# A change to a kernel

A Trainium2 kernel in raw Bass. Each change is traced through the code before it is run; then its result is given, and at the end why.

## The inputs

From the reference program:

~~~python
kernel_name = 'mk_seq_preln_d2_jaxref_r8_b5bab5'
~~~

The reference program's inputs, by name, type and shape:

~~~text
L0_attn_seq: float32 [2, 1024, 128]
L0_attn_ln_g: float32 [128]
L0_attn_ln_b: float32 [128]
L0_attn_in_proj_w: float32 [512, 128]
L0_attn_conv_w: float32 [256, 4]
L0_attn_conv_b: float32 [256]
L0_attn_x_proj_w: float32 [40, 256]
L0_attn_dt_proj_w: float32 [256, 8]
L0_attn_dt_proj_b: float32 [256]
L0_attn_A_log: float32 [256, 16]
L0_attn_D: float32 [256]
L0_attn_out_proj_w: float32 [128, 256]
L0_attn_res_scale: float32 []
L0_ffn_gate_W: float32 [128, 8]
L0_ffn_gate_b: float32 [8]
L0_ffn_W1: float32 [8, 128, 256]
L0_ffn_b1: float32 [8, 256]
L0_ffn_W2: float32 [8, 256, 128]
L0_ffn_b2: float32 [8, 128]
L0_ffn_ln_gamma: float32 [128]
L0_ffn_ln_beta: float32 [128]
L1_attn_Wq: float32 [6, 128, 128]
L1_attn_Wk: float32 [6, 128, 128]
L1_attn_bq: float32 [6, 128]
L1_attn_bk: float32 [6, 128]
L1_attn_ln1_w: float32 [6, 128]
L1_attn_ln1_b: float32 [6, 128]
L1_attn_ln2_w: float32 [6, 128]
L1_attn_ln2_b: float32 [6, 128]
L1_attn_ln3_w: float32 [6, 128]
L1_attn_ln3_b: float32 [6, 128]
L1_attn_W1: float32 [6, 512, 128]
L1_attn_b1: float32 [6, 512]
L1_attn_W2: float32 [6, 128, 512]
L1_attn_b2: float32 [6, 128]
L1_ffn_w_gate: float32 [352, 128]
L1_ffn_w_up: float32 [352, 128]
L1_ffn_w_down: float32 [128, 352]
~~~

## The kernel

This version passes the check below. Parts that the changes do not touch are left out, as marked.

~~~python
from contextlib import ExitStack
import concourse.bass as bass
from concourse import mybir
F32 = mybir.dt.float32
BF16 = mybir.dt.bfloat16
ALU = mybir.AluOpType
ACT = mybir.ActivationFunctionType
AX = mybir.AxisListType
T, D, NT = 2048, 128, 16
B, L, RT = 2, 1024, 8
NL, NHEAD, DH = 6, 16, 8
EPS = 1e-5
ISD = float(1.0 / (8.0 ** 0.5))
# ... lines 14 to 20 stand in the diff
                15: "z0", 16: "z1", 17: "xpbc xpdt", 20: "btp dtp0", 21: "dtp1", 28: "utp0", 29: "utp1"},
         "ACT": {6: "xt", 17: "silu0 silu1 silu2 silu3", 20: "hi dr", 22: "mid bt", 23: "abs0", 24: "abs1 exp", 27: "ln",
                 30: "ut0 ut1"},
         "DVE": {-4: "bn", -3: "var", 0: "xn", 18: "rest", 20: "low", 22: "one", 25: "sum"},
         "POOL": {-3: "pow", 3: "res", 26: "u0", 27: "u1"}}
DONE = {"PE": {14: "outp"}, "ACT": {}, "DVE": {2: "y2", 4: "yz0", 5: "yz1", 14: "x1"}, "POOL": {}}
GATES0 = {"PE": {106: "etr", 108: "egate", 116: "eot"},
          "ACT": {108: "etr", 113: "eexp", 120: "eot"},
          "DVE": {100: "bn0", 103: "n0", 109: "gl", 112: "top"},
          "POOL": {100: "pow0"}}
def side(engine, p):
    out = []
    for k in range(CHUNKS):
        out += [(k, x) for x in DONE[engine].get(p - 32 * (k + 1), "").split()]
        if k:
            out += [(k, x) for x in READY[engine].get(p - 32 * (k - 1), "").split()]
# ... lines 37 to 45 left out
def spare_banks():
    order = in_order("PE", 0) + [x for p in range(-4, CSTEPS + 32) for x in side("PE", p)]
    uses = [(k, x) for k, x in order if x in SPARE]
    table = {}
    for m, (k, x) in enumerate(uses):
        wait = None
# ... lines 52 to 55 left out
        table[x, k] = (6 + m % 2, wait)
    return table
FIRST, SECOND, UNITS = (0, 8, 32, 40), (16, 24, 48, 56), 64
# ... lines 59 to 76 left out
def norms():
    order = [(0, 0)] + [(int(x[2]), j) for p in range(UNITS + 20) for j, x in beside("DVE", p) if x[:2] == "bn"]
# ... lines 79 to 85 left out
def seventh_bank():
    table, last = {}, None
    for p in range(UNITS + 20):
        for j, x in beside("PE", p):
            if x in EXPERTS:
                table[x, j] = last
                name, per, add = EXPERTS[x]
                last = (name, per * j + add)
    return table
TILES = NL * B * RT
BLOCKS = 2 * TILES
PAIRS = BLOCKS * 4
N = 2 * PAIRS
HALF_N = TILES // 4
BLOCK_DUE = {"PE": {},
             "ACT": {(3, "b"): "evac"},
             "DVE": {(5, "m"): "turn"},
             "POOL": {(3, "f"): "rel0 rel1"}}
TILE_DUE = {"PE": {(5, "h"): "attend0 attend1", (6, "g"): "attend2 attend3"},
            "ACT": {},
            "DVE": {(7, "m"): "add1 bn0"},
            "POOL": {}}
HALF_DUE = {"PE": {(17, "h"): "h2t", (18, "h"): "ff1_00 ff1_01", (19, "g"): "ff1_10 ff1_11",
# ... lines 109 to 111 left out
            "ACT": {(18, "b"): "h2c", (19, "b"): "re0", (20, "a"): "re1", (21, "b"): "re2", (24, "a"): "re3",
                (40, "a"): "pjc", (41, "b"): "pjo0", (42, "a"): "pjo1"},
            "DVE": {(11, "e"): "bn10 bn11", (12, "m"): "bn12 bn13", (29, "e"): "add2", (30, "e"): "bn20 bn21 bn22",
                (31, "m"): "bn23"},
            "POOL": {(7, "f"): "pv0", (8, "f"): "pw0", (9, "f"): "ln00 ln01 ln02 ln03 ln04 ln05 ln06",
# ... lines 117 to 126 stand in the diff
        for p in HALF_DUE[engine].get((step - 32 * half - 31, place), "").split():
# ... lines 128 to 135 stand in the diff
        for p in TILE_DUE[engine].get((step - 8 * tile - 7, place), "").split():
            out.append((tile, p))
    for block in range(max(0, step // 4 - 2), min(BLOCKS, step // 4 + 1)):
        for p in BLOCK_DUE[engine].get((step - 4 * block - 3, place), "").split():
            out.append((block, p))
    return out
EMPTIED = {"attend0": ("add1", 1, 1), "h2t": ("h2c", 1, 1), "ff1_00": ("relu", 4, 1), "ff1_10": ("relu", 4, 2),
           "ff1_20": ("relu", 4, 3), "ff1_30": ("relu", 4, 4), "ff2_0": ("add2", 1, 1), "pjt": ("pjc", 1, 5),
           "pjq00": ("pjo", 2, 9), "pjq10": ("pjo", 2, 10)}
def emptied_before():
    table, last = {}, None
    pieces = [(j - 4, x) for u in range(UNITS + 20) for j, x in beside("PE", u)]
    for n, p in pieces + [x for q in range(STEPS) for place in "gh" for x in due("PE", q, place)]:
        if p in EMPTIED:
            table[p, n] = last
            name, per, add = EMPTIED[p]
            last = (name, per * n + add)
# ... lines 153 to 159 left out
class Chain:
    def __init__(self, e, sem):
        self.e, self.sem, self.n = e, sem, 0
    def then(self, inst):
        inst.then_inc(self.sem, 1)
        self.n += 1
        self.e.wait_ge(self.sem, self.n)
def build(nc, io):
    ctx = ExitStack()
    with ctx:
        s = Sems(nc, ctx)
        V, A_, G, PE_ = nc.vector, nc.scalar, nc.gpsimd, nc.tensor
        def sbuf(c, name, shape, dt=F32):
            return c.enter_context(nc.sbuf_tensor(name, shape, dt))
        bank = [ctx.enter_context(nc.psum_tensor(f"bank{i}", [128, 1024], F32)) for i in range(4)]
        def pb(i):
            return bank[i // 2][:, (i % 2) * 512:(i % 2) * 512 + 512]
        X = sbuf(ctx, "X", [128, NT, D])
        ident = sbuf(ctx, "ident", [128, 128])
        tiny = sbuf(ctx, "tiny", [128, 16])
        mhalf = sbuf(ctx, "mhalf", [128, 16])
# ... lines 181 to 213 left out
        BANKS = spare_banks()
        def ln_mem(c, tag, n):
            return [sbuf(c, tag + "_st", [128, n, 6]), sbuf(c, tag + "_mv", [128, n, 2]),
                    *[sbuf(c, tag + x, [128, n]) for x in ("_va", "_rs", "_nb")]]
        LN = {}
        pa.close()
        pk, pn, pm = ExitStack(), ExitStack(), ExitStack()
        QS = sbuf(pk, "QS", [128, 2, NHEAD, 512], BF16)
        KS = sbuf(pk, "KS", [128, 2, NHEAD, L], BF16)
        H = sbuf(pn, "H", [128, 3, RT, 129])
# ... lines 224 to 239 left out
        R = sbuf(pm, "R", [128, NT, D])
        RTr = sbuf(pm, "RTr", [128, T])
        OT = sbuf(pm, "OT", [16, 512])
        EN = [ln_mem(pm, f"en{i}", NT) for i in range(3)]
# ... lines 244 to 257 left out
        ZA = sbuf(pt, "ZA", [128, 2, 4, 128])
        HB = sbuf(pt, "HB", [128, 4, 128])
# ... lines 260 to 267 left out
        spare = QS[:, 0, :, :].rearrange("p h t -> p (h t)").bitcast(F32)
        wg, wd = spare[:, 0:768].rearrange("p (n d) -> p n d", n=6), spare[:, 768:1120]
        wT, wdT = spare[:, 1120:1888].rearrange("p (n d) -> p n d", n=2), spare[:, 1888:2272].rearrange("p (n d) -> p n d", n=3)
        wa_, wc_, ws_, wr_ = spare[:, 2272:3040], spare[:, 3040:3808], spare[:, 3808:3856], spare[:, 3856:3904]
        wo = {"wqk": 0, "w1": 256, "w2": 768, "ln": 1280, "bqk": 1280 + 896, "b1": 1280 + 898}
        pt.close()
        pn.close()
        def rel_of(r0):
# ... lines 276 to 295 stand in the diff
        def next_h(half):
            l, b, hf, u = unit(half)
            return H[:, (u + 2) % 3, 4 * hf:4 * hf + 4, 0:128]
        def w_(name, a=0, n=None):
# ... lines 300 to 307 stand in the diff
            return pb(BANKS[p, j][0]) if scan else pb(6)
        def toks(k):
            return slice(k * CH, k * CH + CH)
        def side_pe(e, k, p):
            o = None
            if (p, k) in BANKS:
                at, wait = BANKS[p, k]
                o = pb(at)
# ... lines 316 to 318 left out
            if p == "trx":
                e.wait_ge(s["xn"], 5 * k + 4)
                for t in range(4):
                    inst = PE_.transpose(o[:, t * 128:t * 128 + 128], XNA[:, t, :], ident[:, :])
                inst.then_inc(s["trx"], 1)
            elif p[:4] == "conv":
                c, j = divmod(int(p[4]), 4)
                o = pb(BANKS[f"conv{4 * c}", k][0])
                if c + j == 0:
                    e.wait_ge(s["xt"], k + 1)
                    e.wait_ge(s["wx"], 4)
                    e.wait_ge(s["mhalf"], 2)
# ... lines 331 to 333 left out
            elif p[0] == "z":
                c = int(p[1])
                PE_.matmul(o, w_("in_proj", 256 + c * 128, 128), XT[:, b, 3 + h * CH:3 + h * CH + CH], start=True, stop=True).then_inc(s["zproj"], 1)
# ... lines 337 to 367 left out
        def scan_pe(e):
# ... lines 369 to 382 left out
            def spread(g):
                k, st_ = divmod(g, 16)
# ... lines 385 to 407 left out
        def fence_pe(e, k):
            e.wait_ge(s["fence_act"], k)
            e.wait_ge(s["fence_dve"], k)
            e.wait_ge(s["fence_pool"], k)
            PE_.matmul(bank[3][0:1, 1023:1024], ident[:, 0:1], ident[:, 0:1], start=True, stop=True).then_inc(s["fence_pe"], 1)
            e.wait_ge(s["fence_pe"], k)
# ... lines 414 to 519 left out
        def attention_pe(e):
            e.wait_ge(s["mask"], 4)
            def scores(x):
                group, hq = divmod(x, 4)
                half, r0 = group // 16, group % 16 * 32
# ... lines 525 to 530 left out
                if x >= 3:
                    e.wait_ge(s["exp"], x - 2)
# ... lines 533 to 537 left out
            def weigh(x):
# ... lines 539 to 541 left out
                if x % 8 == 0 and block:
                    e.wait_ge(s["evac"], block)
                for k in range(4):
                    inst = PE_.matmul(pb(6)[32 * k:32 * k + 32, 256 * grp:256 * grp + 256], dg[:, x // 2 % 3, x % 2, :],
# ... lines 546 to 549 left out
            for q in range(STEPS):
                old = 0 <= q - 2 < PAIRS
                if 2 * q + 3 < N:
                    scores(2 * q + 3)
                for n, p in due("PE", q, "g"):
                    post_pe(e, n, p)
                if old:
# ... lines 557 to 632 stand in the diff
            if p == "xt":
                e.wait_ge(s["trx"], k + 1)
                A_.activation(XT[:, b, 3 + h * CH:3 + h * CH + CH], pb(BANKS["trx", k][0]), ACT.Identity, bias=c_("ln_b"),
                              scale=c_("ln_g")).then_inc(s["xt"], 1)
            elif p[:4] == "silu":
                c = int(p[4]) % 2
                if int(p[4]) < 2:
                    e.wait_ge(s["conv"], 2 * k + c + 1)
                    A_.activation(XS[:, c, toks(k)], pb(BANKS[f"conv{4 * c}", k][0]), ACT.Silu, bias=c_("conv_b", c, 1)).then_inc(s["silu"], 1)
                else:
                    e.wait_ge(s["zproj"], 2 * k + c + 1)
                    A_.activation(Z[:, c, toks(k)], pb(BANKS[f"z{c}", k][0]), ACT.Silu).then_inc(s["silu"], 1)
            elif p == "hi":
                e.wait_ge(s["xproj"], 2 * k + 1)
                A_.activation(BC3[0:96, toks(k)], pb(BANKS["xpbc", k][0])[0:96, :], ACT.Copy).then_inc(s["bc_hi"], 1)
            elif p == "dr":
# ... lines 649 to 651 left out
                A_.activation(DR[:, :], pb(BANKS["xpdt", k][0])[0:8, :], ACT.Copy).then_inc(s["dr"], 1)
            elif p == "mid":
# ... lines 654 to 656 left out
                A_.activation(MB[:, :], rest[:, :], ACT.Copy).then_inc(s["bc_mid"], 1)
            elif p == "bt":
                e.wait_ge(s["btp"], k + 1)
                A_.activation(BT[:, par, :, :], pb(BANKS["btp", k][0])[:, 0:64].rearrange("p (t n) -> p t n", t=4), ACT.Copy).then_inc(s["bt"], 1)
            elif p[:3] == "abs":
# ... lines 662 to 667 left out
                A_.activation(E1[:, c, :], o, ACT.Abs, bias=c_("dt_b", c, 1)).then_inc(s["dt_abs"], 1)
            elif p == "exp":
                e.wait_ge(s["dt_abs"], 2 * k + 2)
                A_.activation(E1[:, :, :], E1[:, :, :], ACT.Exp, scale=-1.0).then_inc(s["dt_exp"], 1)
            elif p == "ln":
                e.wait_ge(s["dt_one"], k + 1)
                A_.activation(E2[:, :, :], E2[:, :, :], ACT.Ln).then_inc(s["dt_ln"], 1)
# ... lines 675 to 679 left out
        def scan_act(e):
# ... lines 681 to 686 left out
            for p in range(-4, CSTEPS + 32):
                if 0 <= p < CSTEPS:
                    g, c = divmod(p, 2)
                    k, st_ = divmod(g, 16)
# ... lines 691 to 707 left out
        def fence_act(e, k):
            A_.activation(tiny[0:1, 1:2], tiny[0:1, 0:1], ACT.Copy).then_inc(s["fence_act"], 1)
            e.wait_ge(s["fence_act"], k)
            e.wait_ge(s["fence_pe"], k)
# ... lines 712 to 746 left out
        def post_act(e, n, p):
# ... lines 748 to 754 left out
            elif p == "h2c":
                e.wait_ge(s["h2t"], n + 1)
                A_.activation(hT[:, :], o, ACT.Copy).then_inc(s["h2c"], 1)
            elif p[:2] == "re":
                fc = int(p[2])
                e.wait_ge(s["ff1"], 8 * n + 2 * fc + 2)
                if fc == 0:
                    e.wait_ge(s["pq_store"], 16 * min(4 + n, HALF_N))
                    if n:
                        e.wait_ge(s["ff2"], 8 * n)
                A_.activation(fT[:, fc, :], o, ACT.Relu, bias=wl(l, "b1", fc, 1)).then_inc(s["relu"], 1)
            elif p == "pjc":
                e.wait_ge(s["pjt"], n + 5)
                A_.activation(hT[:, :], o, ACT.Copy).then_inc(s["pjc"], 1)
            elif p in ("pjo0", "pjo1"):
                i = int(p[3])
                bq = bqs[:, (l + 1) % 2:(l + 1) % 2 + 1]
                if n % 4 == 0 and i == 0:
                    e.wait_ge(s[f"ld_wl{(l + 1) % 2}"], 16 * ((l + 1) // 2 + 1))
                    A_.activation(bq, wl(l + 1, "bqk", 0, 1), ACT.Copy, scale=ISD).then_inc(s["bq"], 1)
                    e.wait_ge(s["bq"], l + 2)
                e.wait_ge(s["pjq"], 4 * n + 2 * i + 18)
                if i == 0 and n > -4:
                    e.wait_ge(s["split"], 16 * n + 64)
                if i == 0:
                    A_.activation(QF[:, 0, :], o, ACT.Identity, bias=bq, scale=ISD).then_inc(s["pjo"], 1)
                else:
                    A_.activation(QF[:, 1, :], o, ACT.Identity, bias=wl(l + 1, "bqk", 1, 1)).then_inc(s["pjo"], 1)
        def attention_act(e):
            def soft(x):
# ... lines 785 to 790 left out
                A_.activation(E[:, x % NE, :], bank[x % 3][:, :], ACT.Exp, bias=NM[:, x % 4:x % 4 + 1],
                              accum_out=ZS[:, pair % 4, j:j + 1]).then_inc(s["exp"], 1)
            for q in range(STEPS):
                for j, place in enumerate("ab"):
                    if q < PAIRS:
# ... lines 796 to 864 stand in the diff
                e.wait_ge(s[f"ld_x{k}"], 16)
                for i in range(4 * k, 4 * k + 4):
                    V.bn_stats(xst[:, i, :], X[:, i, :]).then_inc(s["xbn"], 1)
            elif p == "var":
                e.wait_ge(s["xbn"], 10 * k + 4)
                for i in range(4 * k, 4 * k + 4):
                    V.bn_aggr(xmv[:, i, :], xst[:, i, :]).then_inc(s["xbn"], 1)
                e.wait_ge(s["xbn"], 10 * k + 8)
                V.tensor_scalar(xva[:, k, 0, :], xmv[:, r, 1], EPS, None, ALU.add).then_inc(s["xbn"], 1)
                V.tensor_scalar(xva[:, k, 1, :], xmv[:, r, 1], 1.0 + EPS, EPS * EPS, ALU.mult, ALU.add).then_inc(s["xbn"], 1)
            elif p == "xn":
# ... lines 876 to 878 left out
                for t in range(4):
                    V.tensor_scalar(XNA[:, t, :], X[:, 4 * k + t, :], xmv[:, 4 * k + t, 0:1], xrs[:, k, 1, t:t + 1],
                                    ALU.subtract, ALU.mult).then_inc(s["xn"], 1)
                V.scalar_tensor_tensor(xnb[:, r], xmv[:, r, 0], -1.0, xrs[:, k, 0, :], ALU.mult, ALU.mult).then_inc(s["xn"], 1)
            elif p == "rest":
                e.wait_ge(s["bc_hi"], k + 1)
                V.tensor_tensor(rest[:, :], pb(BANKS["xpbc", k][0])[0:96, :], BC3[0:96, toks(k)], ALU.subtract).then_inc(s["bc_rest"], 1)
            elif p == "low":
                e.wait_ge(s["bc_mid"], k + 1)
                V.tensor_copy(BC3[32:64, toks(k)], MB[32:64, :])
                V.tensor_tensor(BC3[64:96, toks(k)], rest[64:96, :], MB[64:96, :], ALU.subtract).then_inc(s["bc_low"], 1)
            elif p == "one":
                e.wait_ge(s["dt_exp"], k + 1)
                own.then(V.tensor_scalar(E2[:, :, :], E1[:, :, :], 1.0, None, ALU.add))
                V.scalar_tensor_tensor(E1[:, :, :], E2[:, :, :], 1.0, E1[:, :, :], ALU.subtract, ALU.subtract).then_inc(s["dt_one"], 1)
# ... lines 894 to 898 left out
            elif p == "y2":
                for c in range(2):
                    e.wait_ge(s["y"], 32 * k + 30 + c + 1)
                    V.scalar_tensor_tensor(XS[:, c, toks(k)], XS[:, c, toks(k)], c_("D", c, 1), pb(c), ALU.mult, ALU.add).then_inc(s["y2"], 1)
# ... lines 903 to 949 left out
        def fence_dve(e, k):
            V.memset(tiny[0:1, 4:5], 0.0).then_inc(s["fence_dve"], 1)
            e.wait_ge(s["fence_dve"], k)
            e.wait_ge(s["fence_pe"], k)
        def expert_dve(e, own, j, p, scan=False):
            r = tiles(j)
            if p[:2] == "bn":
                k = int(p[2])
                m = NORM[k, j]
                st_, mv, va, rs, nb = EN[k]
                src = X if k != 1 else R
# ... lines 961 to 973 left out
            elif p in ("n0", "n1", "n2"):
                k = int(p[1])
                st_, mv, va, rs, nb = EN[k]
# ... lines 977 to 979 left out
                for i in range(4 * j, 4 * j + 4):
                    dst = H[:, j // 2, i % 8, 0:128] if k == 2 else R[:, i, :]
                    src = R if k == 1 else X
# ... lines 983 to 1050 left out
        def post_dve(e, n, p):
# ... lines 1052 to 1065 left out
            elif p == "bn0":
                a, r = n // 4 % 2, n % 4
                e.wait_ge(s["add1"], n + 1)
                V.bn_stats(st[:, a, 0, r, :], ZA[:, a, r, :]).then_inc(s["tbn0"], 1)
            elif p == "add2":
                e.wait_ge(s["ff2"], 8 * n + 8)
                e.wait_ge(s["h2b"], 4 * n + 4)
                V.tensor_tensor(HB[:, :, :], pb(7).rearrange("p (n d) -> p n d", n=4), ZA[:, n % 2, :, :], ALU.add).then_inc(s["add2"], 1)
            else:
                k, a, t = int(p[2]), n % 2, int(p[3])
                src = (ZA[:, a], ZA[:, a], HB)[k]
                if k == 1:
                    e.wait_ge(s["tln"], 12 * n + 1 + t)
# ... lines 1079 to 1085 stand in the diff
            own.then(V.tensor_scalar(sc, sc, 1.0 / 6.0, 1e-12, ALU.mult, ALU.max))
            own.then(V.reciprocal(rs, sc))
            own.then(V.tensor_scalar(rs, rs, 1.0 - 2.0 ** -22, None, ALU.mult))
# ... lines 1089 to 1096 stand in the diff
                    return
                e.wait_ge(s["scores"], x + 1)
                if x >= 4:
                    e.wait_ge(s["exp"], x - 3)
                V.tensor_reduce(NM[:, x % 4:x % 4 + 1], bank[x % 3][:, :], AX.X, ALU.max, negate=True).then_inc(s["rowmax"], 1)
            rowmax(0)
            for q in range(STEPS):
                rowmax(2 * q + 1)
                if 0 <= q - 1 < PAIRS:
                    pair = q - 1
                    e.wait_ge(s["exp"], 2 * pair + 2)
                    if pair >= 4:
                        e.wait_ge(s["diag"], pair - 3)
                    V.reciprocal(RZ[:, pair % 4, :], ZS[:, pair % 4, :]).then_inc(s["rz"], 1)
# ... lines 1111 to 1150 stand in the diff
            fence_dve(e, 1)
# ... lines 1152 to 1165 stand in the diff
                G.tensor_tensor(xrs[:, k, :, :].rearrange("p a n -> p (a n)"), xva[:, k, :, :].rearrange("p a n -> p (a n)"), mhalf[:, 0:8],
                                ALU.pow).then_inc(s["xrs"], 1)
                e.wait_ge(s["xrs"], 2 * k + 1)
                G.tensor_scalar(xr1[:, 4 * k:4 * k + 4], xrs[:, k, 0, :], 1.0, 1.0, ALU.mult, ALU.add).then_inc(s["xrs"], 1)
            elif p == "res":
                e.wait_ge(s["xn"], 5 * k + 5)
                e.wait_ge(s["xrs"], 2 * k + 2)
                for i in range(4 * k, 4 * k + 4):
                    G.tensor_scalar(X[:, i, :], X[:, i, :], xr1[:, i:i + 1], xnb[:, i:i + 1], ALU.mult, ALU.add).then_inc(s["seq_res"], 1)
# ... lines 1175 to 1181 left out
        def scan_pool(e):
            G.memset(mhalf[:, :], -0.5).then_inc(s["mhalf"], 1)
            e.wait_ge(s["mhalf"], 1)
            e.wait_ge(s["tiny"], 1)
            G.memset(XT[:, :, 0:3], 0.0).then_inc(s["mhalf"], 1)
# ... lines 1187 to 1209 left out
        def fence_pool(e, k):
            G.memset(tiny[0:1, 5:6], 0.0).then_inc(s["fence_pool"], 1)
            e.wait_ge(s["fence_pool"], k)
            e.wait_ge(s["fence_pe"], k)
# ... lines 1214 to 1240 left out
        def post_pool(e, n, p):
            l, b, hf, u = unit(n)
            a = n % 2
            if p[:2] == "pv":
# ... lines 1245 to 1249 left out
                x, y, done = st[:, a, k, :, :], smp[:, a, k, :, :], 24 * n + 8 * k
# ... lines 1251 to 1268 left out
            elif p[:3] == "rel":
                grp = int(p[3])
                e.wait_ge(s["evac"], n + 1)
                y = acc[:, n % 2, 256 * grp:256 * grp + 256].rearrange("p (i c) -> p i c", i=8)
                G.tensor_tensor(y, y, rel_of(n % 16 * 64 + 32 * grp), ALU.mult).then_inc(s["rel"], 1)
            elif p[:2] == "ln":
                k, h, j = int(p[2]), int(p[3]) // 4, int(p[3]) % 4
                src, dst = (ZA[:, a], ZA[:, a], HB)[k], (ZA[:, a], HB, next_h(n))[k]
                two = dst[:, 2 * h:2 * h + 2, :]
                if j < 2:
# ... lines 1279 to 1281 left out
                    G.tensor_scalar(dst[:, t, :], src[:, t, :], smp[:, a, k, t, 1:2], smp[:, a, k, t, 3:4], ALU.mult, ALU.add).then_inc(s["tnorm"], 1)
# ... lines 1283 to 1293 left out
            elif p[:2] == "sp":
                i, t = divmod(int(p[2:4]), 4)
                w = slice(128 * t, 128 * t + 128)
# ... lines 1297 to 1300 left out
                if i:
                    e.wait_ge(s["split"], 16 * n + 64 + 4 * i - 3 + t)
                if i == 0:
                    G.tensor_scalar(PQ[:, 0:2, w], QF[:, :, w], 1.0, 0.0, ALU.mult, ALU.add).then_inc(s["split"], 1)
                elif i == 1:
                    G.tensor_tensor(QF[:, :, w], QF[:, :, w], PQ[:, 0:2, w], ALU.subtract).then_inc(s["split"], 1)
                elif i == 2:
                    G.tensor_scalar(PQ[:, 2:4, w], QF[:, :, w], 1.0, 0.0, ALU.mult, ALU.add).then_inc(s["split"], 1)
                else:
                    G.tensor_tensor(PQ[:, 4:6, w], QF[:, :, w], PQ[:, 2:4, w], ALU.subtract).then_inc(s["split"], 1)
            elif p == "fin":
# ... lines 1312 to 1323 stand in the diff
                e.wait_ge(s["rz"], pair + 1)
                if pair >= 3:
                    e.wait_ge(s["weigh"], 2 * pair - 4)
                G.tensor_tensor(dg[:, pair % 3, :, :], mask[:, :].unsqueeze(1).to_broadcast([128, 2, 32]),
                                RZ[:, pair % 4, :].unsqueeze(2).to_broadcast([128, 2, 32]), ALU.mult).then_inc(s["diag"], 1)
            for q in range(STEPS):
                if 0 <= q - 1 < PAIRS:
# ... lines 1331 to 1358 stand in the diff
        def stack_k(e, n):
            l, b, hf, u = unit(n)
            e.wait_ge(s["pq_store"], 16 * (n + 1))
            e.wait_ge(s["zrows"], 2)
            if l:
                e.wait_ge(s["scores"], 128 * (u - 1))
            for i in range(3):
                for j in range(3):
                    r0 = i * 24 + j * 8
                    e.dma_start(KS[r0:r0 + 8, b, :, hf * 512:hf * 512 + 512],
# ... lines 1369 to 1380 left out
        def store_qk(e, n):
            l, b, hf, u = unit(n)
            e.wait_ge(s["split"], 16 * n + 16)
# ... lines 1384 to 1387 left out
        def attention_sp(e):
# ... lines 1389 to 1397 left out
            e.wait_ge(s["scores"], 64 * (HALF_N - 1))
            e.dma_start(wg, io["f_gu"].rearrange("(n p) d -> p n d", p=128)).then_inc(s["ld_f"], 16)
            e.dma_start(wd, io["f_down"]).then_inc(s["ld_f"], 16)
        def sync(e):
            def load_x(k):
                e.dma_start(X[:, 4 * k:4 * k + 4, :], io["x"][k * CH:k * CH + CH, :].rearrange("(n p) d -> p n d", p=128)).then_inc(s[f"ld_x{k}"], 16)
            load_x(0)
            e.dma_start(cst[:, :], io["cst"]).then_inc(s["ld_cst"], 16)
            e.dma_start(ident[:, :], io["ident"]).then_inc(s["ld_id"], 16)
# ... lines 1407 to 1416 left out
            fence_sp(e, 1)
# ... lines 1418 to 1420 left out
                stack_k(e, n)
                if n == 0:
                    stack_q(e, 0)
            fence_sp(e, 2)
# ... lines 1425 to 1431 stand in the diff
                            X[:, GT * j:GT * j + GT, :]).then_inc(s["store"], 16)
            e.wait_ge(s["store"], 16 * NG)
        block = ctx.enter_context(nc.Block())
        block.tensor(tensor)
# ... lines 1436 to 1439 left out
def kernel(**inputs):
# ... lines 1441 to 1445 left out
    def cols(parts):
        at, where, arrs = 0, {}, []
# ... lines 1448 to 1491 left out
    gu = np.zeros((2, 384, 128), f32)
# ... lines 1493 to 1511 left out
~~~

## The check

Each version is built for the chip and then run in the instruction-level simulator with its race detector on. The run must end, and the outputs must be finite and agree with the reference within bounds. A version can fail by a data race, a semaphore race, a deadlock, NaN or inf, wrong values, a read of memory that it has not written, or a refusal by the build. The simulator fills memory that was never written with NaN and refuses most reads of bytes that still belong to an earlier tile.

## Change 1, to the kernel above

~~~diff
--- before.py
+++ after.py
@@ -14,7 +14,6 @@
 WCOLS = 256 + 512 + 512 + 7 * 128 + 6
 NE = 8
 I_, NBL, GT = 352, 22, 2
-LNQ = {"ln5": 0}
 CH, CHUNKS, NH = 512, 4, 6
 CSTEPS = 32 * CHUNKS
 READY = {"PE": {3: "trx", 6: "conv0", 7: "conv1", 8: "conv2", 9: "conv3", 10: "conv4", 11: "conv5", 12: "conv6", 13: "conv7",
@@ -117,10 +116,32 @@
                 (10, "d"): "ln07", (12, "d"): "pv1", (13, "f"): "pw1", (14, "d"): "ln10", (14, "f"): "ln11 ln12",
                 (15, "f"): "ln13", (16, "f"): "ln14 ln15 ln16 ln17", (17, "f"): "hb0", (18, "f"): "hb1",
                 (31, "d"): "pv2", (33, "d"): "pw2", (35, "f"): "ln20", (36, "d"): "ln21", (36, "f"): "ln22",
-                (37, "d"): "ln23", (37, "f"): "ln24", (38, "d"): "ln25", (38, "f"): "ln26", (39, "d"): "ln27",
+                (37, "d"): "ln23", (37, "f"): "ln24", (38, "d"): "ln25", (38, "f"): "ln26", (39, "d"): "ln27", (39, "f"): "fin",
                 (42, "d"): "sp00 sp01", (42, "f"): "sp02 sp03 sp04", (43, "d"): "sp05", (43, "f"): "sp06 sp07",
                 (44, "d"): "sp08 sp09", (44, "f"): "sp10 sp11 sp12 sp13", (46, "d"): "sp14", (47, "d"): "sp15"}}
-STEPS = PAIRS + 50
+STEPS = PAIRS + 70
+LAST = {"PE": {(13, "g"): "wt", (18, "h"): "tq0", (21, "g"): "gu0", (22, "h"): "tq1", (28, "g"): "gu1", (28, "h"): "ht0",
+               (29, "h"): "dn0", (30, "g"): "gu2", (30, "h"): "ht1", (31, "g"): "tq2", (31, "h"): "dn1",
+               (32, "g"): "gu3", (32, "h"): "ht2", (33, "g"): "tq3", (33, "h"): "dn2", (40, "g"): "gu4",
+               (40, "h"): "ht3 dn3", (42, "g"): "gu5", (42, "h"): "ht4 dn4", (44, "g"): "gu6", (44, "h"): "ht5 dn5",
+               (46, "g"): "gu7", (46, "h"): "ht6 dn6", (48, "h"): "ht7 dn7"},
+        "ACT": {(3, "a"): "nx0", (3, "b"): "nx1", (14, "a"): "wt", (19, "a"): "xq0", (22, "a"): "si0 xq1", (24, "b"): "nx2",
+                (28, "a"): "si1", (28, "b"): "hc0", (30, "a"): "si2", (30, "b"): "hc1", (31, "a"): "xq2",
+                (32, "a"): "si3", (32, "b"): "hc2", (33, "a"): "nx3 xq3", (40, "a"): "si4", (40, "b"): "hc3",
+                (42, "a"): "si5", (42, "b"): "hc4", (44, "a"): "si6", (44, "b"): "hc5", (46, "a"): "si7", (46, "b"): "hc6",
+                (48, "b"): "hc7"},
+        "DVE": {(0, "e"): "ls0 ls1", (7, "m"): "wq0 wq1", (12, "m"): "qt0 ls2", (14, "m"): "qt1", (20, "m"): "sw0 qh0",
+                (31, "m"): "sw1 qh1 rd0", (31, "e"): "qt2", (32, "m"): "sw2 ls3 qh2 rd1", (33, "m"): "qt3", (34, "m"): "sw3 qh3 rd2",
+                (40, "m"): "sw4 qh4 rd3", (42, "m"): "sw5 qh5 rd4", (44, "m"): "sw6 qh6 rd5", (46, "m"): "sw7 qh7 rd6",
+                (48, "m"): "rd7"},
+        "POOL": {(3, "d"): "pr0 pr1", (10, "d"): "wr0 wr1", (18, "d"): "rq0 pr2", (19, "d"): "rq1", (22, "d"): "rh0",
+                 (39, "d"): "rh1 rq2 pr3 rh2 rq3 rh3 rh4 rh5 rh6 rh7"}}
+def last(engine, step, place):
+    return LAST[engine].get((step - PAIRS, place), "").split()
+def quant_order():
+    order = [x for at in LAST["DVE"] for x in LAST["DVE"][at].split() if x[:2] in ("qt", "qh")]
+    assert order == [x.replace("rq", "qt").replace("rh", "qh") for at in LAST["POOL"] for x in LAST["POOL"][at].split() if x[:2] in ("rq", "rh")]
+    return {x: i for i, x in enumerate(order)}
 def due(engine, step, place):
     out = []
     for half in range(max(-2, step // 32 - 3), min(HALF_N, step // 32 + 1)):
@@ -128,8 +149,9 @@
             if p[:2] in ("pj", "sp"):
                 if half < HALF_N - 4:
                     out.append((half, p))
-                elif p == "sp00":
-                    out.append((half, "fin"))
+            elif p == "fin":
+                if half >= HALF_N - 4:
+                    out.append((half, p))
             elif half >= 0:
                 out.append((half, p))
     for tile in range(max(0, step // 8 - 2), min(TILES, step // 8 + 1)):
@@ -276,20 +298,20 @@
             return bass.AP(rel[:, :].tensor, 992 - r0, [[1920, 128], [128, 8], [1, 32]])
         def wl(l, name, a, n):
             return WL[l % 2][:, wo[name] + a:wo[name] + a + n]
-        pf = ExitStack()
-        XN = sbuf(pf, "XF", [128, NT, D])
-        XQ = sbuf(pf, "XQ", [128, NT, D])
-        XQT = sbuf(pf, "XQT", [128, T])
-        QA = sbuf(pf, "QA", [128, 2, T])
-        QP = sbuf(pf, "QP", [128, 2, T])
-        QC = sbuf(pf, "QC", [128, 2, 2, 128])
-        HH = sbuf(pf, "HH", [128, 2, GT, I_])
-        HQ = sbuf(pf, "HQ", [128, 2, GT, I_])
-        ee = sbuf(pf, "ee", [128, 2, I_])
-        HT = sbuf(pf, "HT", [128, 2, 3, 128])
-        LN["ln5"] = ln_mem(pf, "ln5", 16)
-        NG = NT // GT
-        pf.close()
+        room, used = KS[:, :, :, :].rearrange("p b h t -> p (b h t)").bitcast(F32), [0]
+        def part(n):
+            used[0] += n
+            return room[:, used[0] - n:used[0]]
+        XN, XQ = (part(NT * D).rearrange("p (n d) -> p n d", n=NT) for _ in range(2))
+        XQT = part(T)
+        QA, QP = (part(2 * GT * I_).rearrange("p (k n) -> p k n", k=2) for _ in range(2))
+        QC = part(2 * 2 * 64).rearrange("p (k a n) -> p k a n", k=2, a=2)
+        HH, HQ = (part(2 * GT * I_).rearrange("p (k t n) -> p k t n", k=2, t=GT) for _ in range(2))
+        ee = part(2 * I_).rearrange("p (k n) -> p k n", k=2)
+        HT = part(2 * 3 * 128).rearrange("p (k c d) -> p k c d", k=2, c=3)
+        lst, lmv = part(NT * 6).rearrange("p (n k) -> p n k", n=NT), part(NT * 2).rearrange("p (n k) -> p n k", n=NT)
+        lva, lnm, lrs, lnb = (part(NT) for _ in range(4))
+        NG, QUANT = NT // GT, quant_order()
         pk.close()
         def unit(half):
             return half // 4, half // 2 % 2, half % 2, half // 2
@@ -300,8 +322,6 @@
             o, w = WAO[name]
             n = w if n is None else n
             return wa[:, o + a:o + a + n]
-        def ln_done(tag, i):
-            return s["ln_out" if i % 2 == 0 else "ln_out_act"], 2 * (LNQ[tag] + i // 4) + i % 4 // 2 + 1
         def tiles(j):
             return slice(4 * j, 4 * j + 4)
         def bank7(p, j, scan):
@@ -557,76 +577,70 @@
                     weigh(2 * q - 4)
                 if 2 * q + 4 < N:
                     scores(2 * q + 4)
+                for p in last("PE", q, "g"):
+                    ffn_pe(e, p)
                 for n, p in due("PE", q, "h"):
                     post_pe(e, n, p)
                 if old:
                     weigh(2 * q - 3)
-            e.wait_ge(s["fp4w"], 2)
-            e.wait_ge(s["exp"], N)
-            e.wait_ge(s["relu"], 4 * HALF_N)
-            e.wait_ge(s["add2"], HALF_N)
-            for i in range(6):
-                inst = PE_.transpose(pb(i // 3)[:, (i % 3) * 128:(i % 3) * 128 + 128], wg[:, i, :], ident[:, :])
-            for i in range(3):
-                w = min(128, 352 - i * 128)
-                inst = PE_.transpose(pb(2)[0:w, i * 128:i * 128 + 128], wd[:, i * 128:i * 128 + w], ident[:, :])
-            inst.then_inc(s["wt"], 1)
-        def ffn_pe(e):
-            e.wait_ge(s["wt_out"], 1)
-            for j in range(4):
-                if j >= 2:
-                    e.wait_ge(s["xqt"], j - 1)
-                e.wait_ge(s["requant"], j + 1)
+                for p in last("PE", q, "h"):
+                    ffn_pe(e, p)
+        def ffn_pe(e, p):
+            j = int(p[2]) if p[2:] else 0
+            if p == "wt":
+                e.wait_ge(s["fp4w"], 2)
+                e.wait_ge(s["exp"], N)
+                for i in range(6):
+                    inst = PE_.transpose(pb(i // 3)[:, (i % 3) * 128:(i % 3) * 128 + 128], wg[:, i, :], ident[:, :])
+                for i in range(3):
+                    w = min(128, 352 - i * 128)
+                    inst = PE_.transpose(pb(2)[0:w, i * 128:i * 128 + 128], wd[:, i * 128:i * 128 + w], ident[:, :])
+                inst.then_inc(s["wt"], 1)
+            elif p[:2] == "tq":
+                e.wait_ge(s["requant"], QUANT[f"qt{j}"] + 1)
+                if j:
+                    e.wait_ge(s["xqt"], j)
+                else:
+                    e.wait_ge(s["evac"], BLOCKS)
                 for t in range(4):
-                    inst = PE_.transpose(pb(6 + j % 2)[:, t * 128:t * 128 + 128], XQ[:, 4 * j + t, :], ident[:, :])
+                    inst = PE_.transpose(pb(6)[:, t * 128:t * 128 + 128], XQ[:, 4 * j + t, :], ident[:, :])
                 inst.then_inc(s["tr_q"], 1)
-            e.wait_ge(s["xqt"], 4)
-            def gate_up(grp):
-                for t in range(GT):
-                    i = GT * grp + t
+            elif p[:2] == "gu":
+                e.wait_ge(s["xqt"], j // 2 + 1)
+                if j == 0:
+                    e.wait_ge(s["wt_out"], 1)
+                for i in range(GT * j, GT * j + GT):
                     if i >= 2:
                         e.wait_ge(s["swiglu"], i - 1)
                     for a in range(2):
                         inst = PE_.matmul(pb(2 * (i % 2) + a)[:, 0:I_], XQT[:, i * 128:i * 128 + 128], wT[:, a, 0:I_], start=True, stop=True)
                     inst.then_inc(s["gateup"], 1)
-            def down(grp):
+            elif p[:2] == "ht":
+                e.wait_ge(s["requant"], QUANT[f"qh{j}"] + 1)
                 for t in range(GT):
-                    i = GT * grp + t
-                    k = i % 2
-                    e.wait_ge(s["requant"], 4 + grp + 1)
+                    i = GT * j + t
                     if i >= 2:
                         e.wait_ge(s["ht_out"], i - 1)
                     for c in range(3):
                         w = min(128, I_ - c * 128)
-                        inst = PE_.transpose(pb(4 + k)[0:w, c * 128:c * 128 + 128], HQ[:, grp % 2, t, c * 128:c * 128 + w], ident[:, :])
+                        inst = PE_.transpose(pb(4 + t)[0:w, c * 128:c * 128 + 128], HQ[:, j % 2, t, c * 128:c * 128 + w], ident[:, :])
                     inst.then_inc(s["ht"], 1)
+            else:
+                for t in range(GT):
+                    i = GT * j + t
                     e.wait_ge(s["ht_out"], i + 1)
                     if i >= 2:
                         e.wait_ge(s["resid"], i - 1)
                     for c in range(3):
                         w = min(128, I_ - c * 128)
-                        inst = PE_.matmul(pb(6 + k)[:, 0:128], HT[0:w, k, c, :], wdT[0:w, c, :], start=(c == 0), stop=(c == 2))
+                        inst = PE_.matmul(pb(4 + t)[:, 384:512], HT[0:w, t, c, :], wdT[0:w, c, :], start=(c == 0), stop=(c == 2))
                     inst.then_inc(s["down"], 1)
-            gate_up(0)
-            for grp in range(NG + 1):
-                if grp + 1 < NG:
-                    gate_up(grp + 1)
-                if grp:
-                    down(grp - 1)
         def tensor(e):
             scan_pe(e)
             fence_pe(e, 1)
             experts_pe(e)
             fence_pe(e, 2)
             attention_pe(e)
-            fence_pe(e, 3)
-            ffn_pe(e)
-        def ln_act(e, tag, src, dst, n):
-            st_, mv, va, rs, nb = LN[tag]
-            for q in range(n // 4):
-                e.wait_ge(s["ln_nb"], LNQ[tag] + q + 1)
-                for i in (4 * q + 1, 4 * q + 3):
-                    A_.activation(dst[:, i, :], src[:, i, :], ACT.Identity, bias=nb[:, i:i + 1], scale=rs[:, i:i + 1]).then_inc(s["ln_out_act"], 1)
         def side_act(e, k, p):
             b, h = divmod(k, 2)
             par = k % 2
@@ -796,69 +810,43 @@
                         soft(2 * q + j)
                     for n, p in due("ACT", q, place):
                         post_act(e, n, p)
-            e.wait_ge(s["wt"], 1)
-            A_.activation(wT[:, 0, :], pb(0)[:, 0:384], ACT.Copy)
-            A_.activation(wT[:, 1, :], pb(1)[:, 0:384], ACT.Copy)
-            A_.activation(wdT[:, 0:2, :], pb(2)[:, 0:256].rearrange("p (n d) -> p n d", n=2), ACT.Copy)
-            A_.activation(wdT[0:96, 2, :], pb(2)[0:96, 256:384], ACT.Copy).then_inc(s["wt_out"], 1)
-        def ffn_act(e):
-            ln_act(e, "ln5", X, XN, NT)
-            for j in range(4):
+                    for p in last("ACT", q, place):
+                        ffn_act(e, p)
+        def ffn_act(e, p):
+            j = int(p[2]) if p[2:] else 0
+            if p == "wt":
+                e.wait_ge(s["wt"], 1)
+                A_.activation(wT[:, 0, :], pb(0)[:, 0:384], ACT.Copy)
+                A_.activation(wT[:, 1, :], pb(1)[:, 0:384], ACT.Copy)
+                A_.activation(wdT[:, 0:2, :], pb(2)[:, 0:256].rearrange("p (n d) -> p n d", n=2), ACT.Copy)
+                A_.activation(wdT[0:96, 2, :], pb(2)[0:96, 256:384], ACT.Copy).then_inc(s["wt_out"], 1)
+            elif p[:2] == "nx":
+                e.wait_ge(s["ln_nb"], j + 1)
+                for i in range(4 * j, 4 * j + 4):
+                    A_.activation(XN[:, i, :], X[:, i, :], ACT.Identity, bias=lnb[:, i:i + 1], scale=lrs[:, i:i + 1]).then_inc(s["ln_out"], 1)
+            elif p[:2] == "xq":
                 e.wait_ge(s["tr_q"], j + 1)
-                A_.activation(XQT[:, j * 512:j * 512 + 512], pb(6 + j % 2), ACT.Copy).then_inc(s["xqt"], 1)
-            def gate_up(grp):
-                for t in range(GT):
-                    i = GT * grp + t
+                A_.activation(XQT[:, j * 512:j * 512 + 512], pb(6), ACT.Copy).then_inc(s["xqt"], 1)
+            elif p[:2] == "si":
+                for i in range(GT * j, GT * j + GT):
                     e.wait_ge(s["gateup"], i + 1)
                     if i >= 2:
                         e.wait_ge(s["swiglu"], i - 1)
                     A_.activation(ee[:, i % 2, :], pb(2 * (i % 2))[:, 0:I_], ACT.Silu).then_inc(s["fsilu"], 1)
-            def down(grp):
+            else:
                 for t in range(GT):
-                    i = GT * grp + t
-                    k = i % 2
+                    i = GT * j + t
                     e.wait_ge(s["ht"], i + 1)
                     if i >= 2:
                         e.wait_ge(s["down"], i - 1)
-                    A_.activation(HT[:, k, 0:2, :], pb(4 + k)[:, 0:256].rearrange("p (n d) -> p n d", n=2), ACT.Copy)
-                    A_.activation(HT[0:96, k, 2, :], pb(4 + k)[0:96, 256:384], ACT.Copy).then_inc(s["ht_out"], 1)
-            gate_up(0)
-            for grp in range(NG + 1):
-                if grp + 1 < NG:
-                    gate_up(grp + 1)
-                if grp:
-                    down(grp - 1)
+                    A_.activation(HT[:, t, 0:2, :], pb(4 + t)[:, 0:256].rearrange("p (n d) -> p n d", n=2), ACT.Copy)
+                    A_.activation(HT[0:96, t, 2, :], pb(4 + t)[0:96, 256:384], ACT.Copy).then_inc(s["ht_out"], 1)
         def scalar(e):
             scan_act(e)
             fence_act(e, 1)
             experts_act(e)
             fence_act(e, 2)
             attention_act(e)
-            fence_act(e, 3)
-            ffn_act(e)
-        def ln_dve(e, tag, src, dst, n, ready=None):
-            st_, mv, va, rs, nb = LN[tag]
-            q0 = LNQ[tag]
-            for q in range(n // 4 + 1):
-                if q < n // 4:
-                    w = slice(4 * q, 4 * q + 4)
-                    for i in range(4 * q, 4 * q + 4):
-                        if ready:
-                            e.wait_ge(*ln_done(ready, i))
-                        V.bn_stats(st_[:, i, :], src[:, i, :]).then_inc(s["ln_bn"], 1)
-                    e.wait_ge(s["ln_bn"], 9 * (q0 + q) + 4)
-                    for i in range(4 * q, 4 * q + 4):
-                        V.bn_aggr(mv[:, i, :], st_[:, i, :]).then_inc(s["ln_bn"], 1)
-                    e.wait_ge(s["ln_bn"], 9 * (q0 + q) + 8)
-                    V.tensor_scalar(va[:, w], mv[:, w, 1], EPS, None, ALU.add).then_inc(s["ln_bn"], 1)
-                if q:
-                    w = slice(4 * q - 4, 4 * q)
-                    e.wait_ge(s["ln_rstd"], q0 + q)
-                    V.scalar_tensor_tensor(nb[:, w], mv[:, w, 0], -1.0, rs[:, w], ALU.mult, ALU.mult).then_inc(s["ln_nb"], 1)
-                    for i in (4 * q - 4, 4 * q - 2):
-                        V.tensor_scalar(dst[:, i, :], src[:, i, :], mv[:, i, 0:1], rs[:, i:i + 1], ALU.subtract, ALU.mult).then_inc(s["ln_out"], 1)
-            e.wait_ge(*ln_done(tag, n - 1))
-            e.wait_ge(*ln_done(tag, n - 2))
         def side_dve(e, own, k, p):
             r = slice(4 * k, 4 * k + 4)
             if p == "bn":
@@ -1079,7 +1067,7 @@
                 elif t == 0:
                     e.wait_ge(s["add2"], n + 1)
                 V.bn_stats(st[:, a, k, t, :], src[:, t, :]).then_inc(s["tbn"], 1)
-        def fp4_dve(e, own, src, dst, n, x, c, sc, rs, done):
+        def fp4_dve(e, own, src, n, x, c, sc, rs, done):
             def v3(y):
                 return y.rearrange("p (n k) -> p n k", k=16)
             own.then(V.tensor_reduce(sc, v3(src), AX.X, ALU.max, apply_absolute_value=True))
@@ -1089,8 +1077,7 @@
             own.then(V.tensor_tensor(v3(x), v3(src), rs.unsqueeze(2).to_broadcast([128, n // 16, 16]), ALU.mult))
             own.then(V.tensor_scalar(c.bitcast(mybir.dt.uint32), x.bitcast(mybir.dt.uint32), 0x7F800000, None, ALU.bitwise_and))
             own.then(V.tensor_scalar(c, c, 1.0, 1.5 * 2.0 ** 22, ALU.max, ALU.mult))
-            own.then(V.tensor_tensor(x, x, c, ALU.add))
-            V.tensor_tensor(x, x, c, ALU.subtract).then_inc(done, 1)
+            V.tensor_tensor(x, x, c, ALU.add).then_inc(done, 1)
         def attention_dve(e, own):
             def rowmax(x):
                 if x >= N:
@@ -1111,40 +1098,54 @@
                 for n, p in due("DVE", q, "m"):
                     post_dve(e, n, p)
                 rowmax(2 * q + 2)
+                for p in last("DVE", q, "m"):
+                    ffn_dve(e, own, p)
                 for n, p in due("DVE", q, "e"):
                     post_dve(e, n, p)
-            e.wait_ge(s["ld_f"], 32)
-            fp4_dve(e, own, spare[:, 0:768], spare[:, 0:768], 768, wa_, wc_, ws_, wr_, s["fp4_cut"])
-            e.wait_ge(s["fp4w"], 1)
-            fp4_dve(e, own, wd, wd, 352, wa_[:, 0:352], wc_[:, 0:352], ws_[:, 0:22], wr_[:, 0:22], s["fp4_cut"])
-        def ffn_dve(e, own):
-            ln_dve(e, "ln5", X, XN, NT)
-            def quant(u, src, dst, n):
+                for p in last("DVE", q, "e"):
+                    ffn_dve(e, own, p)
+        def ffn_dve(e, own, p):
+            j = int(p[2])
+            r, w = range(4 * j, 4 * j + 4), slice(4 * j, 4 * j + 4)
+            if p == "wq0":
+                e.wait_ge(s["ld_f"], 32)
+                fp4_dve(e, own, spare[:, 0:768], 768, wa_, wc_, ws_, wr_, s["fp4_cut"])
+            elif p == "wq1":
+                e.wait_ge(s["fp4w"], 1)
+                fp4_dve(e, own, wd, 352, wa_[:, 0:352], wc_[:, 0:352], ws_[:, 0:22], wr_[:, 0:22], s["fp4_cut"])
+            elif p[:2] == "ls":
+                e.wait_ge(s["fin"], j + 1)
+                for i in r:
+                    V.bn_stats(lst[:, i, :], X[:, i, :]).then_inc(s["ln_bn"], 1)
+                e.wait_ge(s["ln_bn"], 10 * j + 4)
+                for i in r:
+                    V.bn_aggr(lmv[:, i, :], lst[:, i, :]).then_inc(s["ln_bn"], 1)
+                e.wait_ge(s["ln_bn"], 10 * j + 8)
+                V.tensor_scalar(lva[:, w], lmv[:, w, 1], EPS, None, ALU.add).then_inc(s["ln_bn"], 1)
+                V.tensor_scalar(lnm[:, w], lmv[:, w, 0], -1.0, None, ALU.mult).then_inc(s["ln_bn"], 1)
+            elif p[:2] in ("qt", "qh"):
+                u = QUANT[p]
                 k = u % 2
+                if p[1] == "t":
+                    src = XN[:, w, :].rearrange("p n d -> p (n d)")
+                    e.wait_ge(s["ln_out"], 4 * j + 4)
+                else:
+                    src = HH[:, j % 2, :, :].rearrange("p n d -> p (n d)")
+                    e.wait_ge(s["swiglu"], GT * j + GT)
                 if u >= 2:
                     e.wait_ge(s["requant"], u - 1)
-                fp4_dve(e, own, src, dst, n, QA[:, k, 0:n], QP[:, k, 0:n], QC[:, k, 0, 0:n // 16], QC[:, k, 1, 0:n // 16], s["cut"])
-            for j in range(4):
-                quant(j, XN[:, 4 * j:4 * j + 4, :].rearrange("p n d -> p (n d)"), XQ[:, 4 * j:4 * j + 4, :].rearrange("p n d -> p (n d)"), 512)
-            def gate_up(grp):
+                n = 4 * D if p[1] == "t" else GT * I_
+                fp4_dve(e, own, src, n, QA[:, k, 0:n], QP[:, k, 0:n], QC[:, k, 0, 0:n // 16], QC[:, k, 1, 0:n // 16], s["cut"])
+            elif p[:2] == "sw":
                 for t in range(GT):
-                    i = GT * grp + t
+                    i = GT * j + t
                     e.wait_ge(s["fsilu"], i + 1)
-                    V.tensor_tensor(HH[:, grp % 2, t, :], pb(2 * (i % 2) + 1)[:, 0:I_], ee[:, i % 2, :], ALU.mult).then_inc(s["swiglu"], 1)
-            def down(grp):
+                    V.tensor_tensor(HH[:, j % 2, t, :], pb(2 * (i % 2) + 1)[:, 0:I_], ee[:, i % 2, :], ALU.mult).then_inc(s["swiglu"], 1)
+            else:
                 for t in range(GT):
-                    i = GT * grp + t
+                    i = GT * j + t
                     e.wait_ge(s["down"], i + 1)
-                    V.tensor_tensor(X[:, i, :], pb(6 + i % 2)[:, 0:128], X[:, i, :], ALU.add).then_inc(s["resid"], 1)
-            gate_up(0)
-            for grp in range(NG + 1):
-                if grp + 1 < NG:
-                    gate_up(grp + 1)
-                if grp < NG:
-                    e.wait_ge(s["swiglu"], 2 * grp + 2)
-                    quant(4 + grp, HH[:, grp % 2, :, :].rearrange("p n d -> p (n d)"), HQ[:, grp % 2, :, :].rearrange("p n d -> p (n d)"), GT * I_)
-                if grp:
-                    down(grp - 1)
+                    V.tensor_tensor(X[:, i, :], pb(4 + t)[:, 384:512], X[:, i, :], ALU.add).then_inc(s["resid"], 1)
         def vector(e):
             own = Chain(e, s["dve"])
             scan_dve(e, own)
@@ -1152,14 +1153,6 @@
             experts_dve(e, own)
             fence_dve(e, 2)
             attention_dve(e, own)
-            fence_dve(e, 3)
-            ffn_dve(e, own)
-        def ln_pool(e, tag):
-            st_, mv, va, rs, nb = LN[tag]
-            for q in range(rs.shape[1] // 4):
-                w = slice(4 * q, 4 * q + 4)
-                e.wait_ge(s["ln_bn"], 9 * (LNQ[tag] + q) + 9)
-                G.tensor_tensor(rs[:, w], va[:, w], mhalf[:, 0:4], ALU.pow).then_inc(s["ln_rstd"], 1)
         def side_pool(e, k, p):
             if p == "pow":
                 e.wait_ge(s["xbn"], 10 * k + 10)
@@ -1312,12 +1305,13 @@
                 r0 = b * 8 + 4 * hf
                 e.wait_ge(s["tln"], 12 * n + 12)
                 G.tensor_tensor(X[:, r0:r0 + 4, :], X[:, r0:r0 + 4, :], next_h(n), ALU.add).then_inc(s["fin"], 1)
-        def requant_pool(e, cut, value, dst, x, sc, done):
+        def requant_pool(e, cut, value, dst, x, c, sc, own, done):
             n = sc.shape[1]
             e.wait_ge(cut, value)
+            own.then(G.tensor_tensor(x, x, c, ALU.subtract))
             G.tensor_tensor(dst.rearrange("p (n k) -> p n k", k=16), x.rearrange("p (n k) -> p n k", k=16),
                             sc.unsqueeze(2).to_broadcast([128, n, 16]), ALU.mult).then_inc(done, 1)
-        def attention_pool(e):
+        def attention_pool(e, own):
             e.wait_ge(s["mask"], 4)
             e.wait_ge(s["ld_rel"], 16)
             def diag(pair):
@@ -1331,28 +1325,38 @@
                     diag(q - 1)
                 for n, p in due("POOL", q, "d"):
                     post_pool(e, n, p)
+                for p in last("POOL", q, "d"):
+                    ffn_pool(e, own, p)
                 for n, p in due("POOL", q, "f"):
                     post_pool(e, n, p)
-            requant_pool(e, s["fp4_cut"], 1, spare[:, 0:768], wa_, ws_, s["fp4w"])
-            requant_pool(e, s["fp4_cut"], 2, wd, wa_[:, 0:352], ws_[:, 0:22], s["fp4w"])
-        def ffn_pool(e):
-            ln_pool(e, "ln5")
-            for j in range(4):
-                requant_pool(e, s["cut"], j + 1, XQ[:, 4 * j:4 * j + 4, :].rearrange("p n d -> p (n d)"),
-                             QA[:, j % 2, 0:512], QC[:, j % 2, 0, 0:32], s["requant"])
-            for grp in range(NG):
-                if grp >= 2:
-                    e.wait_ge(s["ht"], 2 * (grp - 2) + 2)
-                requant_pool(e, s["cut"], 5 + grp, HQ[:, grp % 2, :, :].rearrange("p n d -> p (n d)"),
-                             QA[:, grp % 2, 0:GT * I_], QC[:, grp % 2, 0, 0:GT * NBL], s["requant"])
+        def ffn_pool(e, own, p):
+            j = int(p[2])
+            w = slice(4 * j, 4 * j + 4)
+            if p == "wr0":
+                requant_pool(e, s["fp4_cut"], 1, spare[:, 0:768], wa_, wc_, ws_, own, s["fp4w"])
+            elif p == "wr1":
+                requant_pool(e, s["fp4_cut"], 2, wd, wa_[:, 0:352], wc_[:, 0:352], ws_[:, 0:22], own, s["fp4w"])
+            elif p[:2] == "pr":
+                e.wait_ge(s["ln_bn"], 10 * j + 10)
+                own.then(G.tensor_tensor(lrs[:, w], lva[:, w], mhalf[:, 0:4], ALU.pow))
+                G.tensor_tensor(lnb[:, w], lnm[:, w], lrs[:, w], ALU.mult).then_inc(s["ln_nb"], 1)
+            elif p[:2] == "rq":
+                u = QUANT[f"qt{j}"]
+                requant_pool(e, s["cut"], u + 1, XQ[:, w, :].rearrange("p n d -> p (n d)"),
+                             QA[:, u % 2, 0:4 * D], QP[:, u % 2, 0:4 * D], QC[:, u % 2, 0, 0:32], own, s["requant"])
+            else:
+                u = QUANT[f"qh{j}"]
+                if j >= 2:
+                    e.wait_ge(s["ht"], GT * (j - 2) + GT)
+                requant_pool(e, s["cut"], u + 1, HQ[:, j % 2, :, :].rearrange("p n d -> p (n d)"),
+                             QA[:, u % 2, :], QP[:, u % 2, :], QC[:, u % 2, 0, 0:GT * NBL], own, s["requant"])
         def gpsimd(e):
+            own = Chain(e, s["pool"])
             scan_pool(e)
             fence_pool(e, 1)
             experts_pool(e)
             fence_pool(e, 2)
-            attention_pool(e)
-            fence_pool(e, 3)
-            ffn_pool(e)
+            attention_pool(e, own)
         def fence_sp(e, k):
             for n in ("act", "dve", "pool", "pe"):
                 e.wait_ge(s["fence_" + n], k)
@@ -1425,7 +1429,6 @@
             e.dma_start(rel[:, :], io["rel"]).then_inc(s["ld_rel"], 16)
             e.dma_start(WL[1][:, :], io["wl"][1, :, :]).then_inc(s["ld_wl1"], 16)
             attention_sp(e)
-            fence_sp(e, 3)
             for j in range(NG):
                 e.wait_ge(s["resid"], GT * j + GT)
                 e.dma_start(io["out"][j * GT * 128:(j + 1) * GT * 128, :].rearrange("(n p) d -> p n d", p=128),
~~~

### Trace

1. The diff, in order.
- `LNQ` goes. `fin` moves to slot `(39, "f")`. `STEPS` becomes PAIRS + 70. `LAST`, `last` and `quant_order` appear.
- `due` routes `fin` to halves 20..23.
- The final-stage buffers move from `pf` into `room`, a float32 view of KS.
- PE: `wt`, `tq`, `gu`, `ht`, `dn` become pieces. `tq` uses only `pb(6)`. The down product moves from `pb(6 + k)` to `pb(4 + t)[:, 384:512]`.
- ACT, DVE and Pool are split likewise. The subtract in fp4 moves to Pool, with a new chain on `s["pool"]`.
- Fence 3 goes on all engines.

2. Constants: TILES 96, BLOCKS 192, PAIRS 768, N 1536, HALF_N 24. A half's slot `off` falls at step 32·half + 31 + off. For half 23 that is PAIRS + off − 1, so its `fin` is at +38; half 22's is at +6, and those of 21 and 20 are at −26 and −58. Since `r0` is 0, 4, 8, 12, `ls{j}` waiting `fin >= j + 1` gets the right tiles.

3. Does `room` fit? KS holds 2·16·1024 bf16, or 16384 floats. XN and XQ take 4096, XQT reaches 6144, QA and QP 8960, QC 9216, HH and HQ 12032, ee 12736, HT 13504, the statistics 13632, and four vectors 13696. It fits. QC needs 44 of its 64 entries, QA 704 of 704.

4. Can a write to `room` overtake a score matmul's read of KS? `lst`, in batch 1's half, is written first, at DVE (0,"e"). `rowmax(1535)` ran on DVE at q = 767 after `scores >= 1536`, so every score matmul had ended. ACT and Pool write only after `ln_bn`, `ln_nb` or `cut`, which descend from that. Closed without fence 3.

5. Counts. `ls` adds 4 + 4 + 2 = 10 to `ln_bn`; the waits 10j+4, 10j+8 and 10j+10 agree. `nx` adds 4 to `ln_out`, and `qt` waits 4j+4. QUANT: qt0=0, qt1=1, qh0=2, qh1=3, qt2=4, qh2=5, qt3=6, qh3=7, then qh4=8 to qh7=11. Pool's order rq0 rq1 rh0 rh1 rq2 rh2 rq3 rh3… matches, so the assert holds. The Sems body is left out; nothing printed shows that `s["pool"]` is taken.

6. fp4. DVE ends with x + c and increments `cut`. Pool subtracts c, waits for itself, then multiplies. QA, QP and QC slot u%2 is reused after `requant >= u - 1`, that is, after u−2 was consumed. For weights, `wq1` waits `fp4w >= 1` before reusing `wa_`. Both operands are SBUF float32, legal on Pool. Closed.

7. Deadlock at the crowded places?
- `wq1` (DVE +7) needs Pool +10. Pool up to `wr0` at +10 needs DVE only up to tile 95's `bn0` at +6 and `wq0`, which comes before `wq1` on DVE at +7. Fine.
- `sw0` (DVE +20) needs `si0` (ACT +22) and `gu0` (PE +21), which need `xqt 1`, `wt_out` and `rq0` at Pool +18. Fine.
- `ht1` (PE +30) needs `rh1` at Pool +39, after `fin` at +38. Half 23's DVE statistics end at +30, before DVE's `ls3` at +32. Fine.
- `ls3` waits `fin 4`; `pr3` waits `ls3`; `rh2` waits `qh2`; `nx3` sits behind `hc2`, which waits `ht2`, then `rh2`; `qt3` waits `nx3`. No cycle.
- Later, `gu4` needs `sw3`, `dn3` needs `rd2`, `rd3` needs `dn3`. Last trip: `gu7` tile 15 needs `swiglu 14` from `sw6`; `rd7` needs `down 16`. It ends.

8. `wt` writes banks 0, 1, 2 after `exp >= N`, so score readers are done. The `relu` and `add2` waits went, but `add2` reads `pb(7)`, which no new piece touches. `tq0` writes `pb(6)` after `evac >= 192`; `tq1` waits `xqt 1`. `gu` waits `wt_out`, then `swiglu >= i - 1`. Closed. post_pe's bank lines are left out.

9. Banks 4 and 5 now hold two products: transposes at columns 0:384 and the down product at 384:512. Who keeps DVE's `rd` apart from the next `ht`? `rd0` reads `pb(4)[:, 384:512]` and `pb(5)[:, 384:512]` after `down >= 1` and `>= 2`. `ht1` writes `pb(4)[:, 0:384]`, and waits `requant >= QUANT["qh1"] + 1` = 4 and `ht_out >= 1`. It has no `resid` wait; that one is in `dn1`, after it on PE.

10. Does `requant >= 4` imply `rd0`? `rh1` waits `cut >= 4`, raised by `qh1`. DVE's list at (31,"m") is "sw1 qh1 rd0": the increment comes before `rd0`. PE's earlier waits in `gu2` are `swiglu >= 3` and `>= 4`, from `sw1`, again before `rd0`. Pool's route through `fin` stems from DVE at +30 or earlier. Nothing orders `rd0` before `ht1`.

11. The other trips. At (32,"m") `qh2` precedes `rd1`, while `ht2` waits `requant >= 6`. At (40,"m") `qh4` precedes `rd3`, while `ht4` waits 9. At (46,"m") `qh7` precedes `rd6`, while `ht7` waits 12. The pattern is the same. ACT's `hc1` read of `pb(4)[:, 0:256]` follows `ht1`, so it is also unordered with `rd0`.

12. Bytes are disjoint, but the Trainium skill's PSUM page says that two engines on one bank and quadrant at once collide even at disjoint columns, and asks for guards by bank. The old code kept the down product in banks 6 and 7, with `resid` guarding reuse. In time, `rh1`'s two Pool operations probably give `rd0` room to finish, so a check that looks only at actual overlap, or only at bytes, might see nothing.

13. Forecast: arithmetic, counts, space and progress hold. The fault met first is the unordered PE write against DVE read in banks 4 and 5, `ht1` against `rd0`. It lacks an edge on every schedule, though actual overlap is only possible; hence a bank-conflict data race, with real doubt.

Verdict before the run: it fails with a data race (chance of passing: 42 in 100).

### Result

The version failed with a data race.

~~~text
PsumBankConflict: PSUM bank conflict (core 0): PE WRITE(bank2) and the earlier DVE READ(bank2) both use PSUM bank 4, partitions 0-31, and nothing orders them: the earlier instruction is DVE instruction #3976 and engine PE is only synchronized with DVE instructions through #3975.
Prior Instruction I-44507 : DVE TensorTensor wait:S[s_down]>=1 out=[dt.float32@X_set:[[2048, 128], [1, 128]]] in=[dt.float32@bank2_set+384:[[1024, 128], [1, 128]], dt.float32@X_set:[[2048, 128], [1, 128]]] op=AluOpType.add  update:S[s_resid]++1
Current Instruction I-26025 :  PE Matmult wait:S[s_ht_out]>=1 out=[dt.float32@bank2_set:[[1024, 128], [1, 128]]] in=[dt.float32@ident_set:[[128, 128], [1, 128]], dt.float32@KS_set+11328:[[16384, 128], [1, 128]]] start_tensor_calc=True stop_tensor_calc=True is_transpose=True tile_size=(128, 128) tile_position=(0, 0) 
~~~

## Trying a fix

Steps 9 and 10 found this fault: the PE write is `ht1`'s first transpose into `pb(4)`, waiting `s_ht_out>=1`. DVE instruction #3976 is `rd0`'s read at column 384, whose `s_resid` increment that transpose never awaits, so PE knows DVE only through #3975.

~~~diff
--- before.py
+++ after.py
@@ -622,4 +622,5 @@
                     if i >= 2:
                         e.wait_ge(s["ht_out"], i - 1)
+                        e.wait_ge(s["resid"], i - 1)
                     for c in range(3):
                         w = min(128, I_ - c * 128)
~~~

Tile i shares its bank with tile i-2, whose `rd` read raises `resid` to i-1, so every trip is closed. Progress holds: `ht` of group j already needs `qh` of group j, DVE's next piece is `rd` of group j-1, and PE issued the `dn` it needs earlier. ACT's `hc` reads follow the guarded transposes. The remaining risk is a second fault in left-out lines or in values that the first stop hid. Chance of passing: 84 in 100.

The patched version passed the check.

The run confirms that `ht1` is now ordered behind `rd0` and that the sums and progress hold in the simulator; the patched version was not run on a chip. The patch cures the fault. It gives up any overlap of tile i's transposes with the `rd` read of tile i-2; the first tile of a group may still overlap the `rd` read of tile i-1, which is in the other bank. The `resid` wait in `dn` now asks for a count already awaited in `ht`, so it adds no order.

## Why change 1 failed

The deciding rule, in the message and the Trainium skill's PSUM page, is that engines are kept apart by bank and quadrant, even at disjoint columns. Before the change the down product had banks 6 and 7, and the `resid` wait before its matmul guarded them.

On a chip, simultaneous access would raise `PSUM_COLLISION` and corrupt data. Whether it happens depends on timing, since two Pool operations sit between; not run.

The trace in hindsight. Steps 9 and 10 decided it. The sums recount: PAIRS 768, `room` 13696 of 16384, `qh1` at 3, `qh7` at 11, `fin` of half 23 at +38. Step 12's doubt, that a check "might see nothing", was a guess; the message settles that the checker asks for an ordering by bank. Step 5 on `s["pool"]` and step 8 on the bank of `post_pe` rested on left-out lines. Step 11's later pairs and the `hc1` read with `rd0` were not reported; the patched version orders them too, since each `ht` now waits for the `rd` that used its bank.

To carry over. When a PSUM result moves into free columns of another bank, check every other engine's accesses to that bank and quadrant: a reader of the moved columns needs an edge to the next writer of the old ones. A producer's increment issued before that reader on its queue gives none.
